# A change to a kernel

A Trainium2 kernel in raw Bass. Each change is traced through the code before it is run; then its result is given, and at the end why.

## The inputs

The reference program's inputs, by name, type and shape:

~~~text
x: float32 [4, 512, 512]
ctx_512: float32 [4, 512, 128]
L0_xattn_W_k: float32 [128, 128]
L0_xattn_b_k: float32 [128]
L0_xattn_ln_gamma: float32 [512]
L0_xattn_ln_beta: float32 [512]
L0_ffn_w_gate: float32 [2048, 512]
L0_ffn_w_up: float32 [2048, 512]
L0_ffn_w_down: float32 [512, 2048]
L1_ffn_gate_w: float32 [512, 8]
L1_ffn_w0: float32 [8, 512, 1024]
L1_ffn_w1: float32 [8, 512, 1024]
L1_ffn_wo: float32 [8, 1024, 512]
L1_ffn_decoder_segment_ids: int32 [4, 512]
L1_ffn_decoder_positions: int32 [4, 512]
~~~

## The kernel

This version passes the check below. Parts that the changes do not touch are left out, as marked.

~~~python
import math
from contextlib import ExitStack
import concourse.bass as bass
import numpy as np
from concourse import mybir
F32 = mybir.dt.float32
F32R = mybir.dt.float32r
BF16 = mybir.dt.bfloat16
I32 = mybir.dt.int32
ALU = mybir.AluOpType
ACT = mybir.ActivationFunctionType
AX = mybir.AxisListType
P = 128
BATCH, SEQ, D = 4, 512, 512
TILES = BATCH * SEQ // P
ST = SEQ // P
DC = D // P
CTX = 128
FF = 2048
FC = FF // P
# ... lines 21 to 23 left out
MTILES = 2 * TILES + EXPERTS - 1
# ... lines 25 to 29 left out
class Count:
    def __init__(self, eng, sem, carrier=None):
        self.eng, self.sem, self.n, self.loops, self.carrier = eng, sem, 0, [], carrier
    def enter(self, i, per):
        self.loops.append((i, per, self.n))
    def leave(self, times):
        _, per, before = self.loops.pop()
        assert self.n - before == per, (self.n - before, per)
        self.n = before + per * times
# ... lines 39 to 41 left out
    def wait(self):
# ... lines 43 to 46 left out
        if self.carrier is not None:
            self.eng.sem_inc(self.carrier, 1)
# ... lines 49 to 51 left out
class Map:
    def __init__(self, nc, start, end):
        self.nc, self.start, self.at, self.end = nc, start, start, end
    def again(self):
        self.at = self.start
    def tile(self, name, shape, dtype=F32):
# ... lines 58 to 60 left out
        assert self.at <= self.end, (name, self.at - self.end)
        return t
def network(nc, x, ctx_512, w_k, b_k, ln_gamma, ln_beta, w_gate, w_up, w_down, gate_w, w0, w1, wo,
            c_ident, c_hadamard, c_before, c_routing, out):
    with ExitStack() as stack:
# ... lines 66 to 70 left out
        ident = keep.tile("ident", [P, P])
        ident_b = keep.tile("ident_bf16", [P, P], BF16)
# ... lines 73 to 78 left out
        ones = keep.tile("ones", [P, P])
        silu_first = keep.tile("silu_first", [P, 1])
        abs_sum = keep.tile("weight_abs_sum", [P, 3])
        w_mean = keep.tile("weight_scale", [P, 3])
# ... lines 83 to 89 left out
        big = Map(nc, keep.end, keep.end + 112 * 1024)
        small = Map(nc, big.end, nc.sbuf_usable_end)
        first_small = small.start
        raw = [big.tile(f"raw_weight{i}", [P, FF * D // P]) for i in range(2)]
        wgu_t = [big.tile(f"{n}_ternary_t", [P, DC * FF], BF16) for n in ("gate", "up")]
        wd_t = big.tile("down_ternary_t", [P, FC * D], BF16)
        big.again()
        Y = big.tile("inner_t", [P, FC * SEQ])
        Z = big.tile("inner_half_rotated_t", [P, FC * SEQ])
        big.again()
        Y_lo = big.tile("inner_rotated_t_second", [P, FC * SEQ], F32R)
        Z_hi = big.tile("inner_rotated_t_first", [P, FC * SEQ], F32R)
# ... lines 102 to 104 left out
        tern = [small.tile(f"ternary_rows{i}", [P, 512], BF16) for i in range(2)]
        small.start = small.at
        a_p = small.tile("normed_tokens", [P, ST * D])
        a_pt = small.tile("normed_t", [P, DC * SEQ])
        ctx_t = small.tile("context_t", [CTX, BATCH * SEQ])
        kv_t = small.tile("kv_t", [CTX, SEQ])
        kv = small.tile("kv_tokens", [P, ST * CTX])
        o_t = small.tile("pair_product_t", [CTX, SEQ])
        gamma = small.tile("gamma_rows", [P, SEQ])
        beta = small.tile("beta_rows", [P, SEQ])
        wk_sb = small.tile("w_k", [CTX, CTX])
        wk_t = small.tile("w_k_t", [CTX, CTX])
        bk_col = small.tile("b_k_column", [CTX, 1])
# ... lines 118 to 124 left out
        ctx_raw = small.tile("context_tokens", [P, TILES * CTX])
        small.again()
        h_b = small.tile("normed_or_scaled_tokens", [P, ST * D])
# ... lines 128 to 131 left out
        had = small.tile("hadamard", [P, DC * D], F32R)
# ... lines 133 to 135 left out
        q_t = small.tile("quantised_t", [P, DC * SEQ], BF16)
# ... lines 137 to 139 left out
        q2_t = small.tile("inner_quantised_t", [P, FC * P], BF16)
# ... lines 141 to 153 left out
        tail = Map(nc, big.end - 16 * 1024, big.end)
        ctx_c = tail.tile("context_tokens_again", [P, TILES * CTX])
# ... lines 156 to 169 left out
        BLOCK = DC * MOE
        w_r = Map(nc, first, small.end).tile("expert_weight_parts", [P, (small.start - first) // 4 + 2 * BLOCK], F32R)
# ... lines 172 to 197 left out
        gw = small.tile("router_weights", [P, DC * EXPERTS])
        before = small.tile("strictly_before", [P, P])
# ... lines 200 to 215 left out
        row8 = {n: small.tile(f"experts_{n}", [P, EXPERTS]) for n in ("tiles", "end", "first")}
# ... lines 217 to 221 left out
        bank = [psum[:, 512 * i:512 * i + 512] for i in range(8)]
        bank_b = [b.bitcast(BF16) for b in bank]
        def tiles(buf, i, n=1, width=D):
            return buf[:, bass.ds(i * width, n * width)]
        ld_const, ld_x, ld_ctx = sem("ld_const"), sem("ld_x"), sem("ld_ctx")
        ld_raw = [sem("ld_raw0"), sem("ld_raw1"), sem("ld_raw2")]
        stored = sem("stored")
        pool_const, dve_const = sem("pool_const"), sem("dve_const")
# ... lines 230 to 233 left out
        a_kvt, a_kvt_sb, a_kv, a_kv_sb = sem("a_kvt"), sem("a_kvt_sb"), sem("a_kv"), sem("a_kv_sb")
        a_out, a_out_sb, a_sim, a_simz = sem("a_out"), sem("a_out_sb"), sem("a_sim"), sem("a_simz")
        a_zg, a_neg, a_exp, a_done = sem("a_zg"), sem("a_neg"), sem("a_exp"), sem("a_done")
        w_abs, w_tot, w_mean_r = sem("w_abs"), sem("w_tot"), sem("w_mean_r")
        w_tern, w_tp, w_evac = sem("w_tern"), sem("w_tp"), sem("w_evac")
        ld_had, had_ready = sem("ld_had"), sem("had_ready")
# ... lines 240 to 264 left out
        def tile_loop(eng, step):
# ... lines 266 to 268 left out
            with eng.Fori(1, (MTILES - 3) // 2) as r:
# ... lines 270 to 273 left out
        def token_tile(buf, st):
            return buf[:].rearrange("p (c n) -> p c n", c=FC)[:, :, st * P:(st + 1) * P]
        def static(i):
            return isinstance(i, int)
        UNITS = BATCH * KVH
        PAIRS = 2 * ST
        def slots(eng, slot, count=None, per=0):
# ... lines 281 to 284 left out
            with eng.Fori(1, BATCH - 1) as b:
                if count:
                    count.enter(b - 1, per)
                for j in range(KVH):
                    slot(b * KVH + j, j, lambda v: True)
                if count:
                    count.leave(BATCH - 2)
            for u in range(UNITS - KVH, UNITS + 2):
                slot(u, u % KVH, bounded)
        block = stack.enter_context(nc.Block())
        @block.sync
        def _(sp):
            sp.dma_start(ident[:], c_ident).then_inc(ld_const, 16)
            sp.dma_start(ctx_raw[:].rearrange("p (t c) -> p t c", c=CTX),
                         ctx_512.rearrange("b (t p) c -> p (b t) c", p=P)).then_inc(ld_ctx, 16)
            sp.dma_start(wk_sb[:], w_k).then_inc(ld_const, 16)
            sp.dma_start(bk_col[:], b_k.rearrange("(p a) -> p a", a=1)).then_inc(ld_const, 16)
            sp.dma_start(gamma[:], ln_gamma.partition_broadcast(P)).then_inc(ld_const, 16)
            sp.dma_start(beta[:], ln_beta.partition_broadcast(P)).then_inc(ld_const, 16)
            sp.dma_start(X[:].rearrange("p (t c) -> p t c", c=D),
                         x.rearrange("b (t p) c -> p (b t) c", p=P)).then_inc(ld_x, 16)
            sp.dma_start(raw[0][:].rearrange("p (t c) -> p t c", c=D),
                         w_gate.rearrange("(t p) c -> p t c", p=P)).then_inc(ld_raw[0], 16)
            sp.dma_start(raw[1][:].rearrange("p (t c) -> p t c", c=D),
                         w_up.rearrange("(t p) c -> p t c", p=P)).then_inc(ld_raw[1], 16)
            sp.wait_ge(a_done, BATCH * ST)
            sp.dma_start(h_b[:], c_hadamard).then_inc(ld_had, 16)
            sp.wait_ge(w_tern, FC)
            sp.wait_ge(w_abs, 1)
            sp.dma_start(raw[0][:].rearrange("p (t c) -> p t c", c=FF),
                         w_down.rearrange("(t p) c -> p t c", p=P)).then_inc(ld_raw[2], 16)
            sp.wait_ge(b_x, BATCH * ST)
            sp.dma_start(ctx_c[:].rearrange("p (t c) -> p t c", c=CTX),
                         ctx_512.rearrange("b (t p) c -> p (b t) c", p=P)).then_inc(ld_ctx2, 16)
            def load_w_in(e, i):
                sp.dma_start(w_in_raw[e % 2][i][:].rearrange("p (k m) -> p k m", k=DC),
                             (w0, w1)[i][e, :, :].rearrange("(k p) m -> p k m", p=P)).then_inc(ld_w[e % 2], 16)
            def load_wo(e):
                sp.dma_start(wo_raw[:].rearrange("p (k m) -> p k m", k=MOE // P),
                             wo[e, :, :].rearrange("(k p) m -> p k m", p=P)).then_inc(ld_wo, 16)
            load_w_in(0, 0)
            load_w_in(0, 1)
            load_wo(0)
            sp.wait_ge(d_zero, 1)
            sp.dma_start(sorted_x.rearrange("(t p) c -> p t c", p=P),
                         zero_rows[:].rearrange("p (t c) -> p t c", t=1).broadcast_to([P, MTILES, D])).then_inc(d_zf, 16)
            sp.wait_ge(c_x, UNITS)
            sp.dma_start(gw[:].rearrange("p (k e) -> p k e", k=DC), gate_w.rearrange("(k p) e -> p k e", p=P)).then_inc(ld_d, 16)
            sp.dma_start(before[:], c_before).then_inc(ld_d, 16)
            n = TILES * EXPERTS
            sp.dma_start(num_e[:], c_routing[0, 0:n].partition_broadcast(P)).then_inc(ld_d, 16)
            sp.dma_start(num_tile[:], c_routing[1:2, 0:MTILES * EXPERTS]).then_inc(ld_d, 16)
            sp.wait_ge(d_xn, TILES)
            sp.dma_start(out.rearrange("b (t p) c -> p (b t) c", p=P), X[:].rearrange("p (t c) -> p t c", c=D)).then_inc(x_saved, 16)
            sp.wait_ge(x_saved, 16)
            load_w_in(1, 0)
            sp.wait_ge(d_sc, 2 * TILES * 16)
            load_w_in(1, 1)
            sp.wait_ge(wo_parts, 1)
            load_wo(1)
            sp.wait_ge(d_plan, 1)
            for e in range(2, EXPERTS + 1):
                end = sp.value_load(row8_i["wait"][0:1, e - 2:e - 1], min_val=1, max_val=MTILES + 1)
                sp.wait_ge(e_wo, end)
                if e < EXPERTS:
                    load_w_in(e, 0)
                    load_w_in(e, 1)
                    sp.wait_ge(wo_parts, e)
                    load_wo(e)
            sp.dma_start(X2[:].rearrange("p (t c) -> p t c", c=D), out.rearrange("b (t p) c -> p (b t) c", p=P)).then_inc(x_back, 16)
            for t in range(TILES):
                sp.wait_ge(d_out, 2 * t + 2)
                sp.dma_start(out[t // ST, (t % ST) * P:(t % ST + 1) * P, :], X2[:, t * D:(t + 1) * D]).then_inc(stored, 16)
            sp.wait_ge(stored, TILES * 16)
        @block.gpsimd
        def _(pool):
            nc.gpsimd.memset(half_neg[:], -0.5).then_inc(pool_const, 1)
            nc.gpsimd.memset(ones[:], 1.0).then_inc(pool_const, 1)
            nc.gpsimd.memset(magic[:], MAGIC).then_inc(pool_const, 1)
# ... lines 364 to 375 left out
            def phase_b(b):
                for a in range(2):
                    with pool.Fori(0, 4) as i:
                        pool.wait_ge(b_y, 2 + b * FC + a * 8 + 2 * i + 2)
                        pool.sem_inc(pool_waited, 1)
                        y0, y1 = (Y[:, bass.ds((8 * a + i + 4 * h) * SEQ, SEQ)] for h in range(2))
                        nc.gpsimd.tensor_tensor(Z[:, bass.ds((8 * a + i) * SEQ, SEQ)], y0, y1, ALU.add).then_inc(b_half, 1)
                        nc.gpsimd.tensor_tensor(Z[:, bass.ds((8 * a + i + 4) * SEQ, SEQ)], y0, y1, ALU.subtract).then_inc(b_half, 1)
                for st in range(1, ST):
                    pool.wait_ge(b_zhi, b * ST + st + 1)
                    pool.sem_inc(pool_waited, 1)
                    nc.gpsimd.tensor_tensor(token_tile(Y_lo, st), token_tile(Y, st), token_tile(Z_hi, st),
                                            ALU.subtract).then_inc(b_zlo, 1)
            def phase_c(c):
                pool.wait_ge(b_x, BATCH * ST)
# ... lines 391 to 412 left out
                with pool.Fori(0, BATCH) as b:
                    c.enter(b, KVH * 7)
                    for j in range(KVH):
                        unit_parts(c, b, j)
                    c.leave(BATCH)
            def phase_d():
# ... lines 419 to 427 left out
                for t in range(TILES):
                    for k in range(2):
                        pool.indirect_dma_start(out=sorted_x, out_offset=bass.IndirectOffsetOnAxis(ap=slot[k][:, t:t + 1], axis=0),
# ... lines 431 to 433 left out
                for e in range(1, EXPERTS):
                    w_in_split(e, 0)
                    w_in_split(e, 1)
                    end = pool.value_load(row8_i["wait"][0:1, e - 1:e], min_val=1, max_val=MTILES + 1)
                    pool.wait_ge(e_wo, end)
                    pool.sem_inc(pool_waited, 1)
# ... lines 440 to 442 left out
                for t in range(TILES):
                    if t >= 8:
                        pool.wait_ge(d_out, 2 * (t - 8) + 2)
                    for k in range(2):
                        pool.indirect_dma_start(out=xn[:, (2 * t + k) % 16 * D:((2 * t + k) % 16 + 1) * D], out_offset=None,
                                                in_=sorted_y,
                                                in_offset=bass.IndirectOffsetOnAxis(ap=slot[k][:, t:t + 1], axis=0)).then_inc(d_got[t % 8], 16)
            def split(raw, hi, lo, done):
                for h in range(2):
                    s = h * BLOCK // 2
                    w = raw[:, s:s + BLOCK // 2]
                    first_part = w_r[:, hi + s:hi + s + BLOCK // 2]
                    c.step(nc.gpsimd.tensor_tensor(first_part, w, ones[:, 0:1].broadcast_to([P, BLOCK // 2]), ALU.mult))
                    last = nc.gpsimd.tensor_tensor(w_r[:, lo + s:lo + s + BLOCK // 2], w, first_part, ALU.subtract)
                last.then_inc(done, 1)
            def w_in_split(e, i):
                pool.wait_ge(ld_w[e % 2], 32 * (e // 2 + 1))
                pool.sem_inc(pool_waited, 1)
                at = W_IN[e % 2][i]
                split(w_in_raw[e % 2][i], at, at + BLOCK, w_in_parts)
            def wo_split(e):
                pool.wait_ge(ld_wo, 16 * (e + 1))
                pool.sem_inc(pool_waited, 1)
                split(wo_raw, WO, WO + BLOCK, wo_parts)
            def unit_parts(c, b, j):
# ... lines 468 to 473 left out
                mean = mv_all[:, bass.ds(b * 2 * ST, 2 * ST)].rearrange("p (t c) -> p t c", c=2)[:, :, 0:1]
                r = rstd_all[:, bass.ds(b * ST, ST)].rearrange("p (t c) -> p t c", c=1)
                cx = tiles(ctx_c, b * ST, ST, CTX).rearrange("p (t c) -> p t c", c=CTX)[:, :, j * HD:(j + 1) * HD]
# ... lines 477 to 479 left out
                pool.sem_inc(pool_waited, 1)
# ... lines 481 to 490 left out
            pool.wait_ge(pool_const, 3)
            pool.wait_ge(ld_const, 5 * 16)
            nc.gpsimd.tensor_copy(ident_b[:], ident[:]).then_inc(pool_const, 1)
            with pool.Fori(0, BATCH) as b:
                c.enter(b, ST)
                phase_a(b)
                c.leave(BATCH)
            with pool.Fori(0, BATCH) as b:
                inverse_root(2 * BATCH + b + 1)
                phase_b(b)
            phase_c(c)
            phase_d()
        @block.scalar
        def _(act):
            def context_t():
                for b in range(BATCH):
                    act.wait_ge(ctx_t_ps, b + 1)
                    nc.scalar.activation(ctx_t[:, b * SEQ:(b + 1) * SEQ], bank[b], ACT.Copy).then_inc(ctx_t_sb, 1)
                act.wait_ge(ctx_t_ps, BATCH + 1)
                nc.scalar.activation(wk_t[:], bank[4][:, 0:CTX], ACT.Copy).then_inc(ctx_t_sb, 1)
            def phase_a(b):
                act.wait_ge(a_kvt, b + 1)
                nc.scalar.activation(kv_t[:], bank[2], ACT.Identity, bias=bk_col[:, 0:1]).then_inc(a_kvt_sb, 1)
                for st in range(ST):
                    act.wait_ge(a_trans, b * ST + st + 1)
# ... lines 516 to 525 stand in the diff
                                         bias=a_mx[:, st:st + 1], accum_out=a_sum[:, st:st + 1]).then_inc(a_exp, 1)
            def weight_abs(w):
                act.wait_ge(ld_raw[w], 16)
# ... lines 529 to 552 stand in the diff
                for st in range(ST):
                    act.wait_ge(b_trans, b * ST + st + 1)
                    nc.scalar.activation(h_hi[:, st * D:(st + 1) * D], bank[st % 2], ACT.Copy).then_inc(b_trans_sb, 1)
                act.wait_ge(b_fac, b + 1)
                for st in range(ST):
                    nc.scalar.activation(h_b[:, st * D:(st + 1) * D], bank[4 + st], ACT.Identity,
                                         bias=magic[:, 0:1], scale=fac[:, st:st + 1]).then_inc(b_tq, 1)
                act.wait_ge(b_sps, b + 1)
                nc.scalar.activation(scale_rows[:], bank[0], ACT.Copy).then_inc(b_sbc, 1)
                for a in range(2):
                    with act.Fori(0, 4) as i:
                        for h in range(2):
                            n = b * FC + a * 8 + 2 * i + h
                            act.wait_ge(b_g, 2 + n + 1)
                            act.wait_ge(b_y, n + 1)
                            nc.scalar.activation(g_silu[h][:], g_s[h][:], ACT.Silu, scale=w_mean[:, 0:1]).then_inc(b_sl, 1)
                def first_part(st):
                    act.wait_ge(b_rot, 2 * (b * ST + st) + 2)
                    nc.scalar.activation(token_tile(Z_hi, st), token_tile(Y, st), ACT.Copy).then_inc(b_zhi, 1)
                def transposed(n):
                    act.wait_ge(b_tr, 1 + n + 1)
                    nc.scalar.activation(q2_t[:], psum[:, 0:1024].bitcast(BF16), ACT.Copy).then_inc(b_q2ts, 1)
                first_part(0)
                first_part(1)
                act.wait_ge(b_y, 2 + (b + 1) * FC)
                for st in range(ST):
# ... lines 579 to 581 left out
                    for g in range(4):
                        act.wait_ge(b_z, 4 * n + g + 1)
                        nc.scalar.activation(z_s[st % 2][:, g * D:(g + 1) * D], bank[4 + g], ACT.Copy).then_inc(b_zc, 1)
# ... lines 585 to 588 left out
                    nc.scalar.activation(h_b[:], z_s[st % 2][:], ACT.Identity, bias=magic[:, 0:1],
# ... lines 590 to 593 left out
            def attention(u, j, there):
                m, mj = u + 2, (j + 2) % 8
                def evac_parts(out, job, n, done):
                    act.wait_ge(job, n)
                    nc.scalar.activation(out[:], bank[7], ACT.Copy).then_inc(done, 1)
                for i in range(PAIRS):
# ... lines 600 to 602 left out
                    if i == 3 and there(m + 1):
                        r = (mj + 1) % 4
                        act.wait_ge(c_tk, 2 + m + 2)
                        nc.scalar.activation(k_lo[r][0:64, :], bank[7][0:64, :], ACT.Copy).then_inc(c_ek, 1)
                        nc.scalar.activation(k_hi[r][64:P, :], bank[7][64:P, :], ACT.Copy).then_inc(c_ek, 1)
# ... lines 608 to 619 left out
            def phase_d():
                for t in range(TILES):
                    act.wait_ge(d_tr, t + 1)
                    nc.scalar.activation(xn_t[t % 2][:], bank[2 + t % 2], ACT.Copy).then_inc(d_trs, 1)
                act.wait_ge(d_gap, 1)
                nc.scalar.activation(gap_e[:], gap[:], ACT.Exp).then_inc(d_gap_e, 1)
                def load(i, parity):
                    act.wait_ge(e_xtr, i + 1)
                    nc.scalar.dma_start(x_in[parity][:], sorted_x[bass.ds(i * P, P), :]).then_inc(e_ld[parity], 16)
                def store(i, parity):
                    act.wait_ge(e_y, i + 2)
                    nc.scalar.dma_start(sorted_y[bass.ds(i * P, P), :], y_out[parity][:]).then_inc(e_st[parity], 16)
                def x_first(i):
                    act.wait_ge(e_xtr, 2 + i + 1)
                    nc.scalar.activation(x_hi[:], bank[4], ACT.Copy).then_inc(e_xh, 1)
                def step(i, parity):
# ... lines 636 to 643 left out
                    for half in range(2):
                        act.wait_ge(e_htr, 2 + 2 * i + half + 1)
                        nc.scalar.activation(h_hi_d[:, half * 512:(half + 1) * 512], bank[5 + half], ACT.Copy).then_inc(e_hh, 1)
                    if not static(i) or i > 0:
                        store(i - 1, 1 - parity)
                act.wait_ge(d_sc, 2 * TILES * 16)
                load(0, 0)
                load(1, 1)
                x_first(0)
                tile_loop(act, step)
                store(MTILES - 1, 0)
            def phase_c():
                act.wait_ge(c_const, 33)
                act.wait_ge(c_tk, 2 + 1)
                nc.scalar.activation(k_lo[0][0:64, :], bank[7][0:64, :], ACT.Copy).then_inc(c_ek, 1)
                nc.scalar.activation(k_hi[0][64:P, :], bank[7][64:P, :], ACT.Copy).then_inc(c_ek, 1)
                for p in range(2):
# ... lines 661 to 676 stand in the diff
            with act.Fori(0, BATCH) as b:
                phase_b(b)
            act.sem_inc(c_e, 2)
            phase_c()
            phase_d()
        @block.vector
        def _(dve):
            c = Count(dve, dve_step)
            def layer_norm(b, out_tiles, group, written):
                for st in range(ST):
                    c.inc(nc.vector.bn_stats(st6[:, 6 * st:6 * st + 6], tiles(X, b * ST + st)))
                c.wait()
                c.inc(nc.vector.memset(var_eps[:, 0:1], 1.0))
                for st in range(ST):
                    c.inc(nc.vector.bn_aggr(mv[:, 2 * st:2 * st + 2], st6[:, 6 * st:6 * st + 6]))
                c.wait()
                nc.vector.tensor_scalar(var_eps[:], mv[:, 1:2 * ST:2], 1.0, EPS_LN, ALU.mult, ALU.add).then_inc(ln_var, 1)
                dve.wait_ge(ln_rstd, group)
                for st in range(ST):
                    nc.vector.tensor_scalar(out_tiles[:, st * D:(st + 1) * D], tiles(X, b * ST + st),
                                            mv[:, 2 * st:2 * st + 1], rstd[:, st:st + 1],
# ... lines 698 to 703 stand in the diff
                c.wait()
                c.inc(nc.vector.memset(var_eps[:, 0:1], 1.0))
                for st in range(ST):
                    c.inc(nc.vector.bn_aggr(mv[:, 2 * st:2 * st + 2], st6[:, 6 * st:6 * st + 6]))
                c.wait()
                nc.vector.tensor_scalar(var_eps[:], mv[:, 1:2 * ST:2], SCORE_SCALE ** 2, EPS_SCORE,
                                        ALU.mult, ALU.add).then_inc(ln_var, 1)
                dve.wait_ge(ln_rstd, 2 * b + 2)
                c.step(nc.vector.tensor_scalar(a_rs[:], rstd[:], SCORE_SCALE, None, ALU.mult))
                for st in range(ST):
# ... lines 714 to 719 stand in the diff
                                            negate=True).then_inc(a_neg, 1)
                dve.wait_ge(a_exp, b * ST + ST)
                c.step(nc.vector.reciprocal(a_rs[:], a_sum[:]))
                for st in range(ST):
# ... lines 724 to 729 stand in the diff
                c.inc(nc.vector.tensor_scalar(w_thr[:, w:w + 1], w_mean[:, w:w + 1], 0.5, None, ALU.mult))
                c.step(nc.vector.tensor_scalar(w_nthr[:, w:w + 1], w_mean[:, w:w + 1], -0.5, None, ALU.mult))
            def ternary(w, unit, src, h):
                dve.wait_ge(w_tp, unit + 1)
# ... lines 734 to 747 stand in the diff
                    dve.wait_ge(b_trans_sb, b * ST + st + 1)
                    nc.vector.tensor_tensor(h_lo[:, st * D:(st + 1) * D], bank[st % 2], h_hi[:, st * D:(st + 1) * D],
                                            ALU.subtract).then_inc(b_lo, 1)
                for st in range(ST):
                    dve.wait_ge(b_fw, b * ST + st + 1)
                    c.inc(nc.vector.tensor_reduce(am[:, st:st + 1], bank[4 + st], AX.X, ALU.max, apply_absolute_value=True))
                c.wait()
                c.step(nc.vector.tensor_scalar(am_c[:], am[:], HAD_D, EPS_Q, ALU.mult, ALU.max))
                c.inc(nc.vector.tensor_scalar(tok_scale[:], am_c[:], 1.0 / 127.0, None, ALU.mult))
                c.step(nc.vector.reciprocal(am_r[:], am_c[:]))
                nc.vector.tensor_scalar(fac[:], am_r[:], 127.0 * HAD_D, None, ALU.mult).then_inc(b_fac, 1)
                for st in range(ST):
                    last = nc.vector.tensor_scalar(diag[:, st * P:(st + 1) * P], ident[:], tok_scale[:, st:st + 1], None, ALU.mult)
                last.then_inc(b_dg, 1)
                c.step(nc.vector.tensor_scalar(inner_scale[:], tok_scale[:], w_mean[:, 1:2], HAD_FF, ALU.mult, ALU.mult))
                for st in range(ST):
                    dve.wait_ge(b_tq, b * ST + st + 1)
                    nc.vector.tensor_scalar(q_b[:, st * D:(st + 1) * D], h_b[:, st * D:(st + 1) * D], MAGIC, 127.0,
                                            ALU.subtract, ALU.min).then_inc(b_q, 1)
                for st in range(ST):
                    dve.wait_ge(b_qt, b * ST + st + 1)
                    nc.vector.tensor_copy(q_t[:].rearrange("p (k n) -> p k n", k=DC)[:, :, st * P:(st + 1) * P],
                                          bank_b[2 + st % 2][:, 0:512].rearrange("p (k n) -> p k n", k=DC)).then_inc(b_qts, 1)
                for a in range(2):
                    with dve.Fori(0, 4) as i:
                        n = b * FC + a * 8 + 2 * i
# ... lines 774 to 777 left out
                        for h in range(2):
                            dve.wait_ge(b_sl, n + h + 1)
                            dve.wait_ge(b_up, n + h + 1)
                            nc.vector.tensor_tensor(Y[:, bass.ds((8 * a + i + 4 * h) * SEQ, SEQ)], bank[2 + h], g_silu[h][:],
# ... lines 782 to 786 left out
                dve.wait_ge(b_half, (b + 1) * FC)
# ... lines 788 to 792 left out
                for st in range(ST + 1):
                    n = b * ST + st
                    if st < ST:
# ... lines 796 to 806 left out
                        nc.vector.tensor_scalar(q_b[:], h_b[:], MAGIC, 127.0, ALU.subtract, ALU.min).then_inc(b_q2, 1)
# ... lines 808 to 833 left out
            def phase_d():
# ... lines 835 to 881 left out
                c.step(nc.vector.tensor_copy(row8["end"][:, 0:1], row8["tiles"][:, 0:1]))
                for e in range(1, EXPERTS):
                    c.step(nc.vector.tensor_tensor(row8["end"][:, e:e + 1], row8["end"][:, e - 1:e], row8["tiles"][:, e:e + 1], ALU.add))
                c.step(nc.vector.tensor_tensor(row8["first"][:], row8["end"][:], row8["tiles"][:], ALU.subtract))
# ... lines 886 to 930 left out
            def plan_tiles():
# ... lines 932 to 935 left out
                c.inc(nc.vector.tensor_scalar(row8_i["wait"][0:1, :], row8["end"][0:1, :], 1.0, None, ALU.add))
                num = by_mt(num_tile[:])
                c.step(nc.vector.tensor_tensor(by_mt(past_end[:]), num, over_tiles(row8["end"][0:1, :]), ALU.is_ge))
# ... lines 939 to 961 left out
            def x_unit(v, vj):
                at = (v - vj) * (ST * D // KVH)
                return X[:, bass.ds(at, ST * D)].rearrange("p (t c) -> p t c", c=D)[:, :, vj * 64:(vj + 1) * 64]
            def phase_c():
                dve.wait_ge(b_x, BATCH * ST)
                for t in range(TILES):
                    c.inc(nc.vector.bn_stats(st6_all[:, 6 * t:6 * t + 6], X[:, t * D:(t + 1) * D]))
                c.wait()
                for t in range(TILES):
                    c.inc(nc.vector.bn_aggr(mv_all[:, 2 * t:2 * t + 2], st6_all[:, 6 * t:6 * t + 6]))
                c.wait()
                nc.vector.tensor_scalar(ve_all[:], mv_all[:, 1:2 * TILES:2], 1.0, EPS_LN, ALU.mult, ALU.add).then_inc(c_var, 1)
                slots(dve, attention, c, 2 * KVH)
            dve.sem_inc(b_g, 2)
            dve.sem_inc(b_y, 2)
# ... lines 977 to 988 stand in the diff
                phase_b(b)
                c.leave(BATCH)
            dve.sem_inc(c_red, 2)
            dve.sem_inc(c_oe, 1)
            phase_c()
            dve.sem_inc(e_h, 2)
            dve.sem_inc(e_y, 1)
            phase_d()
        @block.tensor
        def _(pe):
            def context_t():
                pe.wait_ge(ld_ctx, 16)
                for b in range(BATCH):
                    for t in range(ST):
                        last = nc.tensor.transpose(bank[b][:, t * P:(t + 1) * P],
                                                   ctx_raw[:, (b * ST + t) * CTX:(b * ST + t + 1) * CTX], ident[:])
                    last.then_inc(ctx_t_ps, 1)
                nc.tensor.transpose(bank[4][:, 0:CTX], wk_sb[:], ident[:]).then_inc(ctx_t_ps, 1)
            def phase_a(b):
                nc.tensor.matmul(bank[2], wk_t[:], ctx_t[:, bass.ds(b * SEQ, SEQ)], start=True, stop=True).then_inc(a_kvt, 1)
                for st in range(ST):
                    pe.wait_ge(a_normed, b * ST + st + 1)
                    if st >= 2:
                        pe.wait_ge(a_trans_sb, b * ST + st - 1)
                    for k in range(DC):
# ... lines 1014 to 1045 stand in the diff
                    for k in range(DC):
                        for part, h in enumerate((h_hi, h_lo)):
                            last = nc.tensor.matmul(bank[4 + st], h[:, st * D + k * P:st * D + (k + 1) * P], had[:, k * D:(k + 1) * D],
                                                    start=(k + part == 0), stop=(k + part == DC))
                    last.then_inc(b_fw, 1)
                for st in range(ST):
                    pe.wait_ge(b_normed, b * ST + st + 1)
                    if st >= 2:
                        pe.wait_ge(b_lo, b * ST + st - 1)
                    for k in range(DC):
                        last = nc.tensor.transpose(bank[st % 2][:, k * P:(k + 1) * P],
                                                   h_b[:, st * D + k * P:st * D + (k + 1) * P], ident[:])
                    last.then_inc(b_trans, 1)
                    if st > 0:
                        rotate(st - 1)
                rotate(ST - 1)
                pe.wait_ge(b_dg, b + 1)
                for st in range(ST):
                    last = nc.tensor.matmul(bank[0][:, st * P:(st + 1) * P], ones[:], diag[:, st * P:(st + 1) * P], start=True, stop=True)
                last.then_inc(b_sps, 1)
                for st in range(ST):
# ... lines 1067 to 1069 left out
                    for k in range(DC):
                        last = nc.tensor.transpose(bank_b[2 + st % 2][:, k * P:(k + 1) * P],
                                                   q_b[:, st * D + k * P:st * D + (k + 1) * P], ident_b[:])
                    last.then_inc(b_qt, 1)
                for a in range(2):
                    with pe.Fori(0, 4) as i:
                        n = b * FC + a * 8 + 2 * i
                        pe.wait_ge(b_qts, b * ST + ST)
                        pe.wait_ge(b_sbc, b + 1)
                        for w, (freed, ready) in enumerate(((b_g, b_gp), (b_y, b_up))):
                            for h in range(2):
                                pe.wait_ge(freed, n + h + 1)
                                for k in range(DC):
                                    last = nc.tensor.matmul(bank[2 * w + h], wgu_t[w][:, bass.ds(k * FF + (8 * a + i + 4 * h) * P, P)],
                                                            q_t[:, k * SEQ:(k + 1) * SEQ], start=(k == 0), stop=(k == DC - 1))
                                last.then_inc(ready, 1)
                pe.wait_ge(b_y, 2 + (b + 1) * FC)
                for st in range(ST + 1):
                    n = b * ST + st
                    if st < ST:
# ... lines 1090 to 1093 left out
                        for g in range(4):
                            pe.wait_ge(b_zc, 4 * n + g + 1)
                            for k in range(DC):
                                at = (g * DC + k) * SEQ + st * P
                                for part, y in enumerate((Z_hi, Y_lo)):
                                    last = nc.tensor.matmul(bank[4 + g], y[:, at:at + P], had[:, k * D:(k + 1) * D],
                                                            start=(k + part == 0), stop=(k + part == DC))
                            last.then_inc(b_z, 1)
                    if st > 0:
                        pe.wait_ge(b_q2, 1 + n)
                        for j in range(FC):
                            last = nc.tensor.transpose(bank_b[j // 8][:, (j % 8) * P:(j % 8 + 1) * P],
                                                       q_b[:, j * P:(j + 1) * P], ident_b[:])
# ... lines 1107 to 1110 left out
                        for j in range(FC):
                            last = nc.tensor.matmul(bank[2 + (st - 1) % 2], q2_t[:, j * P:(j + 1) * P], wd_t[:, j * D:(j + 1) * D],
                                                    start=(j == 0), stop=(j == FC - 1))
                        last.then_inc(b_dn, 1)
            free = []
            def bank_job(ready, inputs, done, freed):
                for s_, v_ in ready + free:
                    pe.wait_ge(s_, v_)
                for t, a in enumerate(inputs):
                    last = nc.tensor.transpose(bank[7][:, t * P:(t + 1) * P], a, ident[:])
# ... lines 1121 to 1182 left out
            def phase_d():
                def logits(t):
                    pe.wait_ge(d_trs, t + 1)
                    for k in range(DC):
                        last = nc.tensor.matmul(bank[0][:, t * EXPERTS:(t + 1) * EXPERTS], xn_t[t % 2][:, k * P:(k + 1) * P],
                                                gw[:, k * EXPERTS:(k + 1) * EXPERTS], start=(k == 0), stop=(k == DC - 1))
                    last.then_inc(d_lg, 1)
                pe.wait_ge(ld_d, 4 * 16)
                for t in range(TILES):
# ... lines 1192 to 1194 left out
                    for k in range(DC):
                        last = nc.tensor.transpose(bank[2 + t % 2][:, k * P:(k + 1) * P],
                                                   xn[:, t * D + k * P:t * D + (k + 1) * P], ident[:])
# ... lines 1198 to 1204 left out
                nc.tensor.matmul(bank[1][:, n:2 * n], ones[:], both[:], start=True, stop=True).then_inc(d_rank, 1)
                def transpose_x(i, parity):
                    pe.wait_ge(e_ld[parity], 8 * (i - parity) + 16)
                    for k in range(DC):
                        last = nc.tensor.transpose(bank[4][:, k * P:(k + 1) * P], x_in[parity][:, k * P:(k + 1) * P], ident[:])
# ... lines 1210 to 1218 left out
                def experts_to(i):
                    return pe.value_load(plan[0:1, bass.ds(3 * i + 2, 1)], min_val=1, max_val=EXPERTS)
                def products(out_bank, hi, lo, at, w_at, start, stop):
                    cols = slice(at, at + P)
                    nc.tensor.matmul(out_bank, hi[:, cols], w_r[:, bass.ds(w_at, 512)], start=start, stop=False)
                    nc.tensor.matmul(out_bank, hi[:, cols], w_r[:, bass.ds(w_at + BLOCK, 512)], start=False, stop=False)
                    return nc.tensor.matmul(out_bank, lo[:, cols], w_r[:, bass.ds(w_at, 512)], start=False, stop=stop)
                def step(i, parity):
                    at = [pe.value_load(plan[0:1, bass.ds(3 * i + w, 1)], min_val=0, max_val=max(W_IN[0][w], W_IN[1][w]))
# ... lines 1228 to 1231 left out
                    for half in range(2):
                        pe.wait_ge(e_h, 2 * i + half + 1)
                        for w in range(2):
                            for k in range(DC):
                                last = products(bank[2 * half + w], x_hi, x_lo, k * P, at[w] + k * MOE + half * 512, k == 0, k == DC - 1)
# ... lines 1237 to 1241 left out
                    for half in range(2):
                        pe.wait_ge(e_h, 2 * i + half + 3)
                        for k in range(4):
                            last = nc.tensor.transpose(bank[5 + half][:, k * P:(k + 1) * P],
                                                       h_d[:, (4 * half + k) * P:(4 * half + k + 1) * P], ident[:])
                        last.then_inc(e_htr, 1)
                pe.wait_ge(d_plan, 1)
                transpose_x(0, 0)
                tile_loop(pe, step)
                down(MTILES - 1)
            pe.sem_inc(e_xtr, 2)
            pe.sem_inc(e_wo, 1)
            pe.sem_inc(e_htr, 2)
            pe.sem_inc(w_tp, 2)
            pe.sem_inc(b_tr, 1)
            pe.sem_inc(b_zc, 4)
            pe.sem_inc(c_tqe, 8)
            pe.sem_inc(c_tk, 2)
            pe.sem_inc(c_pv, 2)
# ... lines 1261 to 1270 stand in the diff
            phase_c()
            phase_d()
def constants():
    h = np.ones((1, 1), np.float32)
    while h.shape[0] < D:
        h = np.block([[h, h], [h, -h]]).astype(np.float32)
    hadamard = h.reshape(DC, P, D).transpose(1, 0, 2).reshape(P, DC * D)
    before = np.triu(np.ones((P, P), np.float32), 1)
    routing = np.zeros((2, 512), np.float32)
    routing[0, :TILES * EXPERTS] = np.tile(EXPERTS - np.arange(EXPERTS), TILES)
    routing[1, :MTILES * EXPERTS] = np.repeat(np.arange(MTILES), EXPERTS)
    return {"c_ident": np.eye(P, dtype=np.float32), "c_hadamard": np.ascontiguousarray(hadamard, np.float32),
            "c_before": before, "c_routing": routing}
_INS = ["x", "ctx_512", "L0_xattn_W_k", "L0_xattn_b_k", "L0_xattn_ln_gamma", "L0_xattn_ln_beta", "L0_ffn_w_gate",
        "L0_ffn_w_up", "L0_ffn_w_down", "L1_ffn_gate_w", "L1_ffn_w0", "L1_ffn_w1", "L1_ffn_wo"]
def kernel(**inputs):
# ... lines 1287 to 1294 left out
    args.append(nc.dram_tensor("out", (BATCH, SEQ, D), F32, kind="ExternalOutput").ap())
# ... lines 1296 to 1298 left out
~~~

## The check

Each version is built for the chip and then run in the instruction-level simulator with its race detector on. The run must end, and the outputs must be finite and agree with the reference within bounds. A version can fail by a data race, a semaphore race, a deadlock, NaN or inf, wrong values, a read of memory that it has not written, or a refusal by the build. The simulator fills memory that was never written with NaN and refuses most reads of bytes that still belong to an earlier tile.

## Change 1, to the kernel above

~~~diff
--- before.py
+++ after.py
@@ -516,10 +516,16 @@
                     nc.scalar.activation(
                         a_pt[:].rearrange("p (k n) -> p k n", k=DC)[:, :, st * P:(st + 1) * P],
                         bank[st % 2].rearrange("p (k n) -> p k n", k=DC), ACT.Copy).then_inc(a_trans_sb, 1)
+                weight_rows(b, 0, 2)
                 act.wait_ge(a_kv, b + 1)
-                nc.scalar.activation(kv[:], bank[3], ACT.Copy).then_inc(a_kv_sb, 1)
+                nc.scalar.activation(kv[:], bank[2], ACT.Copy).then_inc(a_kv_sb, 1)
+                weight_rows(b, 2, 4)
                 act.wait_ge(a_out, b + 1)
                 nc.scalar.activation(o_t[:], bank[2], ACT.Copy).then_inc(a_out_sb, 1)
+                weight_rows(b, 4, 8)
+                if b < 3:
+                    weight_abs(b)
+                weight_rows(b, 8, FC)
                 for st in range(ST):
                     act.wait_ge(a_neg, b * ST + st + 1)
                     nc.scalar.activation(a_e[:, st * SEQ:(st + 1) * SEQ], a_z[:, st * SEQ:(st + 1) * SEQ], ACT.Exp,
@@ -529,24 +535,16 @@
                 if w:
                     act.wait_ge(w_abs, w)
                 nc.scalar.activation(wd_t[:], raw[w % 2][:], ACT.Abs, accum_out=abs_sum[:, w:w + 1]).then_inc(w_abs, 1)
-            def weights():
-                for w in range(2):
-                    wt = wgu_t[w][:].rearrange("p (k f) -> p k f", k=DC)
-                    with act.Fori(0, FC // 2) as i:
-                        for h in range(2):
-                            act.wait_ge(w_tp, 2 + w * FC + 2 * i + h + 1)
-                            nc.scalar.activation(wt[:, :, bass.ds((2 * i + h) * P, P)], t_view(4 + h), ACT.Copy).then_inc(w_evac, 1)
-                    if w == 0:
-                        weight_abs_down()
-                wt = wd_t[:].rearrange("p (f h) -> p f h", f=FC)
-                with act.Fori(0, DC) as hc:
-                    for q in range(4):
-                        act.wait_ge(w_tp, 2 + 2 * FC + 4 * hc + q + 1)
-                        nc.scalar.activation(wt[:, 4 * q:4 * q + 4, bass.ds(hc * P, P)], t_view(4 + q % 2), ACT.Copy).then_inc(w_evac, 1)
-            def weight_abs_down():
-                act.wait_ge(ld_raw[2], 16)
-                act.wait_ge(w_abs, 2)
-                nc.scalar.activation(wd_t[:], raw[0][:], ACT.Abs, accum_out=abs_sum[:, 2:3]).then_inc(w_abs, 1)
+            def weight_rows(b, start, end):
+                for u in range(start, end if b else start):
+                    w = b - 1
+                    if w < 2:
+                        place = wgu_t[w][:].rearrange("p (k f) -> p k f", k=DC)[:, :, u * P:(u + 1) * P]
+                    else:
+                        hc, q = u // 4, u % 4
+                        place = wd_t[:].rearrange("p (f h) -> p f h", f=FC)[:, 4 * q:4 * q + 4, hc * P:(hc + 1) * P]
+                    act.wait_ge(w_tp, 2 + w * FC + u + 1)
+                    nc.scalar.activation(place, t_view(3), ACT.Copy).then_inc(w_evac, 1)
             def t_view(n):
                 return bank_b[n][:, 0:512].rearrange("p (k n) -> p k n", k=4)
             def phase_b(b):
@@ -661,16 +659,12 @@
                     act.wait_ge(c_tqm, p + 1)
                     nc.scalar.activation(q_m[p][:], bank[7], ACT.Copy).then_inc(c_eqm, 1)
                 slots(act, attention)
-            act.sem_inc(w_evac, 2)
             act.sem_inc(b_tq2, 1)
             act.wait_ge(ld_const, 5 * 16)
             act.wait_ge(pool_const, 4)
             context_t()
-            weight_abs(0)
-            weight_abs(1)
-            with act.Fori(0, BATCH) as b:
+            for b in range(BATCH):
                 phase_a(b)
-            weights()
             nc.scalar.activation(silu_first[:], magic[:], ACT.Silu).then_inc(act_step, 1)
             act.wait_ge(ld_had, 16)
             nc.scalar.activation(had[:], h_b[:], ACT.Copy).then_inc(had_ready, 1)
@@ -698,6 +692,7 @@
                                             ALU.subtract, ALU.mult).then_inc(written, 1)
             def phase_a(b):
                 layer_norm(b, a_p, 2 * b + 1, a_normed)
+                weight_rows(b, 0, 8)
                 dve.wait_ge(a_sim, b * ST + ST)
                 for st in range(ST):
                     c.inc(nc.vector.bn_stats(st6[:, 6 * st:6 * st + 6], bank[4 + st]))
@@ -714,6 +709,7 @@
                     nc.vector.tensor_scalar(a_z[:, st * SEQ:(st + 1) * SEQ], bank[4 + st],
                                             mv[:, 2 * st:2 * st + 1], a_rs[:, st:st + 1],
                                             ALU.subtract, ALU.mult).then_inc(a_simz, 1)
+                weight_rows(b, 8, FC)
                 for st in range(ST):
                     dve.wait_ge(a_zg, b * ST + st + 1)
                     nc.vector.tensor_reduce(a_mx[:, st:st + 1], a_z[:, st * SEQ:(st + 1) * SEQ], AX.X, ALU.max,
@@ -724,6 +720,8 @@
                     xt = tiles(X, b * ST + st)
                     nc.vector.scalar_tensor_tensor(out=xt, in0=a_e[:, st * SEQ:(st + 1) * SEQ], scalar=a_rs[:, st:st + 1],
                                                    in1=xt, op0=ALU.mult, op1=ALU.add).then_inc(a_done, 1)
+                if b < 3:
+                    weight_scale(b)
             def weight_scale(w):
                 dve.wait_ge(w_tot, w + 1)
                 c.step(nc.vector.tensor_scalar(w_mean[:, w:w + 1], bank[3][:, w:w + 1], 1.0 / (FF * D), EPS_Q, ALU.mult, ALU.max))
@@ -734,14 +732,10 @@
                 c.step(nc.vector.tensor_scalar(neg[h][:], src, w_nthr[:, w:w + 1], None, ALU.is_lt))
                 nc.vector.scalar_tensor_tensor(out=tern[h][:], in0=src, scalar=w_thr[:, w:w + 1], in1=neg[h][:],
                                                op0=ALU.is_gt, op1=ALU.subtract).then_inc(w_tern, 1)
-            def weights():
-                for w in range(3):
-                    weight_scale(w)
-                    with dve.Fori(0, FC // 2) as i:
-                        c.enter(i, 2)
-                        for h in range(2):
-                            ternary(w, w * FC + 2 * i + h, raw[w % 2][:, bass.ds((2 * i + h) * 512, 512)], h)
-                        c.leave(FC // 2)
+            def weight_rows(b, start, end):
+                for u in range(start, end if b else start):
+                    w = b - 1
+                    ternary(w, w * FC + u, raw[w % 2][:, u * 512:(u + 1) * 512], u % 2)
             def phase_b(b):
                 layer_norm(b, h_b, 2 * BATCH + b + 1, b_normed)
                 for st in range(ST):
@@ -977,12 +971,9 @@
             dve.sem_inc(b_q2, 1)
             dve.wait_ge(ld_x, 16)
             dve.wait_ge(pool_const, 3)
-            with dve.Fori(0, BATCH) as b:
-                c.enter(b, 2 * (2 * ST + 1) + 2)
+            dve.wait_ge(ld_const, 5 * 16)
+            for b in range(BATCH):
                 phase_a(b)
-                c.leave(BATCH)
-            dve.wait_ge(ld_const, 5 * 16)
-            weights()
             dve.wait_ge(had_ready, 1)
             with dve.Fori(0, BATCH) as b:
                 c.enter(b, 2 * ST + 1 + ST + 4 + 4 * ST)
@@ -1014,32 +1005,38 @@
                         last = nc.tensor.transpose(bank[st % 2][:, k * P:(k + 1) * P],
                                                    a_p[:, st * D + k * P:st * D + (k + 1) * P], ident[:])
                     last.then_inc(a_trans, 1)
+                weight_rows(b, 0, 2)
                 pe.wait_ge(a_kvt_sb, b + 1)
                 for t in range(ST):
-                    last = nc.tensor.transpose(bank[3][:, t * CTX:(t + 1) * CTX], kv_t[:, t * P:(t + 1) * P], ident[:])
+                    last = nc.tensor.transpose(bank[2][:, t * CTX:(t + 1) * CTX], kv_t[:, t * P:(t + 1) * P], ident[:])
                 last.then_inc(a_kv, 1)
+                weight_rows(b, 2, 4)
                 pe.wait_ge(a_kv_sb, b + 1)
                 pe.wait_ge(a_trans_sb, b * ST + ST)
                 for k in range(DC):
                     last = nc.tensor.matmul(bank[2], kv[:, k * CTX:(k + 1) * CTX], a_pt[:, k * SEQ:(k + 1) * SEQ],
                                             start=(k == 0), stop=(k == DC - 1))
                 last.then_inc(a_out, 1)
+                weight_rows(b, 4, 6)
                 pe.wait_ge(a_out_sb, b + 1)
                 for st in range(ST):
                     nc.tensor.matmul(bank[4 + st], o_t[:, st * P:(st + 1) * P], kv_t[:], start=True,
                                      stop=True).then_inc(a_sim, 1)
-            def weights():
-                for w in range(3):
-                    pe.wait_ge(w_abs, w + 1)
-                    nc.tensor.matmul(bank[3][:, w:w + 1], ones[:], abs_sum[:, w:w + 1], start=True, stop=True).then_inc(w_tot, 1)
-                    with pe.Fori(0, FC // 2) as i:
-                        for h in range(2):
-                            unit = w * FC + 2 * i + h
-                            pe.wait_ge(w_tern, unit + 1)
-                            pe.wait_ge(w_evac, unit + 1)
-                            for j in range(4):
-                                last = nc.tensor.transpose(bank_b[4 + h][:, j * P:(j + 1) * P], tern[h][:, j * P:(j + 1) * P], ident_b[:])
-                            last.then_inc(w_tp, 1)
+                weight_rows(b, 6, FC)
+                if b < 3:
+                    pe.wait_ge(w_abs, b + 1)
+                    if b:
+                        pe.wait_ge(w_evac, b * FC)
+                    nc.tensor.matmul(bank[3][:, b:b + 1], ones[:], abs_sum[:, b:b + 1], start=True, stop=True).then_inc(w_tot, 1)
+            def weight_rows(b, start, end):
+                for u in range(start, end if b else start):
+                    unit = (b - 1) * FC + u
+                    pe.wait_ge(w_tern, unit + 1)
+                    if unit:
+                        pe.wait_ge(w_evac, unit)
+                    for j in range(4):
+                        last = nc.tensor.transpose(bank_b[3][:, j * P:(j + 1) * P], tern[u % 2][:, j * P:(j + 1) * P], ident_b[:])
+                    last.then_inc(w_tp, 1)
             def phase_b(b):
                 def rotate(st):
                     pe.wait_ge(b_lo, b * ST + st + 1)
@@ -1261,10 +1258,9 @@
             pe.wait_ge(ld_const, 5 * 16)
             context_t()
             pe.wait_ge(ctx_t_sb, BATCH + 1)
-            with pe.Fori(0, BATCH) as b:
+            pe.wait_ge(pool_const, 4)
+            for b in range(BATCH):
                 phase_a(b)
-            pe.wait_ge(pool_const, 4)
-            weights()
             pe.wait_ge(had_ready, 1)
             with pe.Fori(0, BATCH) as b:
                 phase_b(b)
~~~

### Trace

1. Hunks in order.
   - ACT `phase_a`: `kv` now comes from `bank[2]`. `weight_rows` pieces 0-2, 2-4, 4-8 and 8-FC are interleaved, and `weight_abs(b)` stands between the last two.
   - ACT: `weights` and `weight_abs_down` are replaced by `weight_rows`, which reads `t_view(3)` and writes `wgu_t` or `wd_t` (`w_tp`, `w_evac`).
   - ACT start: `sem_inc(w_evac, 2)`, `weight_abs(0)` and `weight_abs(1)` leave, and the `Fori` becomes a Python loop.
   - DVE `phase_a`: rows 0-8 and 8-FC, with `weight_scale(b)` at the end for b < 3.
   - DVE: `weights` becomes `weight_rows` over `raw[w % 2]` and `tern`.
   - DVE start: `ld_const` is waited earlier, the loop is unrolled and the `Count` bookkeeping goes.
   - PE `phase_a`: `kv` transposes go to `bank[2]`; rows 0-2, 2-4, 4-6 and 6-FC go to `bank[3]`; the total goes to `bank[3]` column b.
   - PE start: `pool_const` is waited earlier and the loop is unrolled.
   - The sync and gpsimd blocks have no hunk.

2. `bank[2]` has three uses per batch. PE writes kv_t's product (`a_kvt`) and ACT reads it (`a_kvt_sb`). PE waits `a_kvt_sb, b + 1` and transposes `kv` there (`a_kv`); ACT reads it (`a_kv_sb`). PE waits `a_kv_sb, b + 1` and writes the pair product (`a_out`); ACT reads it (`a_out_sb`). PE waits `a_out_sb, b + 1` before the sim matmuls, so the next batch's first matmul into `bank[2]` comes after that read. Each reuse has its own wait.

3. Do the offsets of `w_tp` and `w_evac` still agree? `pe.sem_inc(w_tp, 2)` stays and ACT waits `2 + w * FC + u + 1`, so transpose number unit must be complete. The initial 2 on `w_evac` is gone, and PE now waits `w_evac, unit`: with a single bank, every earlier unit must be evacuated. For unit 0 it skips the wait. DVE's `ternary` waits `w_tp, unit + 1`; unit 0 needs 1 and has 2, while unit 7 needs 8, which is transposes 0 to 5 done, so `tern[1]` from unit 5 has been consumed. The counts match.

4. Does `bank[3]` conflict between the column total and the rows? At b = 0 there are no rows; PE waits `w_abs` 1 and writes column 0, and DVE reads it in `weight_scale(0)` after `w_tot` 1. At b = 1 the first transpose waits `w_tern` 1, which DVE increments after that read. At the end of b = 1 PE waits `w_evac, 16`, so ACT has finished reading before column 1 is written. Ordered on both sides.

5. Interleaving in b = 1, to see whether the four engines cross. DVE rows 0-7 stand before its `a_sim` wait. Row 7 needs `w_tp` 8, that is PE units 0 to 5, which PE issues as 0-2, 2-4 and 4-6, all before the sim matmuls. PE unit 5 needs `w_evac` 5, hence ACT's evacuation of unit 4, which ACT makes after `o_t`; `a_out` comes before PE's unit 4, so ACT gets there. ACT units 6 and 7 need PE's units 6 and 7, issued after sim, which waits only `a_out_sb`. `weight_abs(1)` then waits `ld_raw[1]` and `w_abs` 1; `raw[1]` is loaded by sync with nothing before it to wait on, and `w_abs` 1 came from b = 0. Rows 8-15 alternate DVE, PE and ACT, and the softmax follows. Batch 1 can end, leaving `a_done` at 8 after two batches.

6. Batch 2 runs `weight_abs(2)`. Its lines include `act.wait_ge(ld_raw[w], 16)`, so ACT waits `ld_raw[2]` at 16. Who raises that? The sync block does: `sp.dma_start(raw[0]...w_down...).then_inc(ld_raw[2], 16)`. What stands in front of it on the sync queue?
   - `sp.wait_ge(a_done, BATCH * ST)`, that is 16;
   - the `h_b` load of the Hadamard matrix;
   - `sp.wait_ge(w_tern, FC)` and `sp.wait_ge(w_abs, 1)`.

   `w_tern` 16 is reached within b = 1 and `w_abs` 1 in b = 0. `a_done` is the question.

7. `a_done` is raised by DVE's `scalar_tensor_tensor` on X, ST = 4 per batch. After b = 0 and b = 1 it is 8. Batch 2's four increments follow `dve.wait_ge(a_exp, b * ST + ST)`, i.e. 12. `a_exp` comes from ACT's Exp activations, which stand in program order after `weight_abs(b)` and `weight_rows(b, 8, FC)`. So ACT at `ld_raw[2]` cannot issue any Exp of batch 2, `a_done` stays at 8, and sync stays at its wait for 16. Batch 3's increments lie later still.

8. Could anything break the cycle? A preloading `sem_inc` on `a_done` of 8 or more would be needed; the printed start lines of each engine raise other semaphores, and a preload would also void the guard on `h_b`. A second load with `ld_raw[2]` is not printed. In the old code `weight_abs_down` ran after all four batches, where `a_done` reaches 16 without it, so the sync order was consistent there. That order is unchanged now.

9. Where the others stop: ACT has evacuated 8 rows in b = 2, so `w_evac` is 24. PE transposes unit 24 and stops for unit 25 at `w_evac` 25. `w_tp` is then 2 + 25 = 27, so DVE issues units 24, 25 and 26 and stops at unit 27, which waits for 28. Pool waits for later work. Every engine is held.

10. Remaining places, briefly. `wd_t` is scratch for three Abs passes and receives the real rows only at b = 3; `weight_abs` waits `w_abs, w`, and w = 2 rows depend on `w_tot` 3, which follows `w_abs` 3. `ident_b` and `ones` are covered by PE's `pool_const` 4, raised by Pool before its own loop. ACT reading `bank[3]` as bf16 and writing bf16 SBUF matches the former `t_view(4)` use; the PSUM page allows reads of any dtype at element alignment.

11. Weighing: the cycle ACT (`ld_raw[2]`) → sync (`a_done` 16) → DVE (`a_exp` 12) → ACT holds on every schedule, since each link is program order on one queue plus a semaphore. No earlier race was found in batches 0 and 1. The forecast is a hang in batch 2 of `phase_a`.

Verdict before the run: it deadlocks (chance of passing: 3 in 100).

### Result

The version deadlocked.

~~~text
DeadlockException: Deadlock detected!
simulate(): machine quiescent with 26 timeline(s) still parked — deadlock:
  core 0 I-1617: parked on SemWait { wait: SyncWait { sync_type: semaphore, id: 105, ant_name: Some("ld_raw2"), wait_mode: sem_ge_imm, wait_value: Some(16), wait_reg: None }, receive_overhead_ns: 4 }
  core 0 I-231: parked on SemWait { wait: SyncWait { sync_type: semaphore, id: 130, ant_name: Some("a_done"), wait_mode: sem_ge_imm, wait_value: Some(16), wait_reg: None }, receive_overhead_ns: 0 }
  core 0 I-3541: parked on SemWait { wait: SyncWait { sync_type: semaphore, id: 135, ant_name: Some("w_tp"), wait_mode: sem_ge_imm, wait_value: Some(28), wait_reg: None }, receive_overhead_ns: 7 }
[cut]
~~~

## Trying a fix

Steps 6 and 7 found this fault: ACT is parked on `ld_raw2` at 16 and sync on `a_done` at 16, where only 8 have come. DVE's `w_tp` wait for 28 is downstream; the rest of the message is cut. The `w_down` load must precede the `a_done` wait, keeping its own two waits.

~~~diff
--- before.py
+++ after.py
@@ -308,10 +308,10 @@
             sp.dma_start(raw[1][:].rearrange("p (t c) -> p t c", c=D),
                          w_up.rearrange("(t p) c -> p t c", p=P)).then_inc(ld_raw[1], 16)
-            sp.wait_ge(a_done, BATCH * ST)
-            sp.dma_start(h_b[:], c_hadamard).then_inc(ld_had, 16)
             sp.wait_ge(w_tern, FC)
             sp.wait_ge(w_abs, 1)
             sp.dma_start(raw[0][:].rearrange("p (t c) -> p t c", c=FF),
                          w_down.rearrange("(t p) c -> p t c", p=P)).then_inc(ld_raw[2], 16)
+            sp.wait_ge(a_done, BATCH * ST)
+            sp.dma_start(h_b[:], c_hadamard).then_inc(ld_had, 16)
             sp.wait_ge(b_x, BATCH * ST)
             sp.dma_start(ctx_c[:].rearrange("p (t c) -> p t c", c=CTX),
~~~

`w_abs` reaches 1 in batch 0 and `w_tern` 16 in batch 1, so the load starts without `a_done`. Those waits still cover both readers of the old `raw[0]`, and `h_b` keeps its wait for 16. Batch 3 reads the new `raw[0]` only after `w_tot` 3, which follows `w_abs` 3. The remaining risk is a fault in batches 2 and 3 or at the entry to `phase_b`, which the hang hid; the printed waits there appear complete. Chance of passing: 88 in 100.

The patched version passed the check.

The run confirms that batches 2 and 3 and the entry to `phase_b` finish once the load moves; the patched version was not run on a chip. The patch cures the fault and gives up nothing of the change: both loads keep the waits they need. "must precede the `a_done` wait" holds only on the sync queue. ACT could instead issue the `w_down` load itself before `weight_abs(2)`, behind the same `w_tern` and `w_abs` waits.

## Why change 1 failed

An engine's later lines cannot pass its own wait, so a load is held by every wait printed ahead of it on its queue, even one that guards another buffer. The rule comes from the code. In the passing kernel `weight_abs_down` ran after all four batches and after ACT's `w_evac` loop for w = 0, so none of the waits ahead of the `w_down` load on the sync queue depended on it. The Trainium skill's page on debugging hangs names unsatisfiable semaphore waits as a cause, so a chip would hang too (not run).

The trace in hindsight. Step 7 decided it, on the order that step 6 found. Step 9's recount of where DVE stops agrees with the message. Step 8 rests partly on left-out lines in excluding a preload or a second load; the message settles that, since both waits are still short of their counts. Step 9's remark that Pool waits for later work is a guess, as Pool's `phase_a` is not printed. The pass of the patched version agrees with the `bank[2]`, `bank[3]` and count checks of steps 2 to 5, though it tests none of them alone. The trace named no second fault, and the run showed none.

To carry over. When a consumer of a loaded buffer moves earlier in its engine's order, for example from after a loop into the loop, read every wait ahead of that load on its issuing queue, and check that none needs an increment that only later iterations, or lines behind the consumer, can give.
